# A change to a kernel

A Trainium2 kernel in Tile. Each change is traced through the code before it is run; then its result is given, and at the end why.

## The reference

~~~python
import numpy as np
import jax
import jax.numpy as jnp
def _softmax(x, axis=-1):
    return jax.nn.softmax(x, axis=axis)
def _gelu(x):
    return jax.nn.gelu(x, approximate=True)
def _silu(x):
    return jax.nn.silu(x)
def _sigmoid(x):
    return jax.nn.sigmoid(x)
def _layernorm(x, axis=-1, eps=1e-05):
    m = jnp.mean(x, axis=axis, keepdims=True)
    v = jnp.var(x, axis=axis, keepdims=True)
    return (x - m) / jnp.sqrt(v + eps)
def _scatter_add(tgt, idx, src, axis=0):
    return tgt.at[idx].add(src)
def _segment_sum(src, seg, n):
    return jax.ops.segment_sum(src, seg, n)
kernel_name = 'mk_sandwich_d1_jaxref_r8_c21502'
def setup_inputs(seed: int=0):
    np.random.seed(seed)
    _w = jnp.asarray
    def _L0_attn_setup():
        import jax, jax.numpy as jnp
        import numpy as np
        Q_DIM = 512
        N_HEADS = 32
        HEAD_DIM = 128
        INNER = N_HEADS * HEAD_DIM
        EPS = 1e-06
        def rms_norm(x, w):
            xf = x.astype(jnp.float32)
            var = jnp.mean(xf * xf, axis=-1, keepdims=True)
            return (w.astype(jnp.float32) * xf * jax.lax.rsqrt(var + EPS)).astype(x.dtype)
        key = jax.random.key(seed)
        ks = jax.random.split(key, 12)
        s = 1.0 / np.sqrt(Q_DIM)
        return {'hidden_states': jax.random.normal(ks[0], (2, 256, Q_DIM), dtype=jnp.float32), 'Wq': jax.random.normal(ks[1], (Q_DIM, INNER), dtype=jnp.float32) * s, 'bq': jnp.zeros((INNER,), dtype=jnp.float32), 'Wk': jax.random.normal(ks[2], (Q_DIM, INNER), dtype=jnp.float32) * s, 'bk': jnp.zeros((INNER,), dtype=jnp.float32), 'Wv': jax.random.normal(ks[3], (Q_DIM, INNER), dtype=jnp.float32) * s, 'bv': jnp.zeros((INNER,), dtype=jnp.float32), 'Wo': jax.random.normal(ks[4], (INNER, Q_DIM), dtype=jnp.float32) * s, 'bo': jnp.zeros((Q_DIM,), dtype=jnp.float32), 'gq': jnp.ones((INNER,), dtype=jnp.float32), 'gk': jnp.ones((INNER,), dtype=jnp.float32)}
    _L0_attn_in = _L0_attn_setup()
    def _L0_ffn_setup():
        import jax, jax.numpy as jnp
        import numpy as np
        MAX_THRESHOLD = 1.0 / 8.0
        SCALING = 32.0 / 16.0
        key = jax.random.key(seed)
        ks = jax.random.split(key, 8)
        B_, S, D, O, E, R = (4, 256, 512, 512, 8, 16)
        sd = 1.0 / np.sqrt(D)
        return {'x': jax.random.normal(ks[0], (B_, S, D), jnp.float32), 'W_base': jax.random.normal(ks[1], (O, D), jnp.float32) * sd, 'b_base': jax.random.normal(ks[2], (O,), jnp.float32) * 0.01, 'W_gate': jax.random.normal(ks[3], (E, D), jnp.float32) * sd, 'W_thr': jax.random.normal(ks[4], (1, D), jnp.float32) * sd, 'b_thr': jax.random.normal(ks[5], (1,), jnp.float32) * 0.01, 'A': jax.random.normal(ks[6], (E, R, D), jnp.float32) * sd, 'B': jax.random.normal(ks[7], (O,), jnp.float32)[None, :, None] * jnp.zeros((E, O, R), jnp.float32) + jax.random.normal(jax.random.fold_in(key, 7), (E, O, R), jnp.float32) * (1.0 / np.sqrt(R))}
    _L0_ffn_in = _L0_ffn_setup()
    _d = {'L0_attn_hidden_states': _L0_attn_in['hidden_states'], 'L0_attn_Wq': _L0_attn_in['Wq'], 'L0_attn_bq': _L0_attn_in['bq'], 'L0_attn_Wk': _L0_attn_in['Wk'], 'L0_attn_bk': _L0_attn_in['bk'], 'L0_attn_Wv': _L0_attn_in['Wv'], 'L0_attn_bv': _L0_attn_in['bv'], 'L0_attn_Wo': _L0_attn_in['Wo'], 'L0_attn_bo': _L0_attn_in['bo'], 'L0_attn_gq': _L0_attn_in['gq'], 'L0_attn_gk': _L0_attn_in['gk'], 'L0_ffn_W_base': _L0_ffn_in['W_base'], 'L0_ffn_b_base': _L0_ffn_in['b_base'], 'L0_ffn_W_gate': _L0_ffn_in['W_gate'], 'L0_ffn_W_thr': _L0_ffn_in['W_thr'], 'L0_ffn_b_thr': _L0_ffn_in['b_thr'], 'L0_ffn_A': _L0_ffn_in['A'], 'L0_ffn_B': _L0_ffn_in['B']}
    _x0 = _d['L0_attn_hidden_states']
    _d['L0_attn_hidden_states'] = jax.random.normal(jax.random.fold_in(jax.random.key(seed), 1), (2, 512, 512), dtype=_x0.dtype)
    del _x0
    return _d
def reference(L0_attn_hidden_states, L0_attn_Wq, L0_attn_bq, L0_attn_Wk, L0_attn_bk, L0_attn_Wv, L0_attn_bv, L0_attn_Wo, L0_attn_bo, L0_attn_gq, L0_attn_gk, L0_ffn_W_base, L0_ffn_b_base, L0_ffn_W_gate, L0_ffn_W_thr, L0_ffn_b_thr, L0_ffn_A, L0_ffn_B):
    def _L0_attn_ref(hidden_states, Wq, bq, Wk, bk, Wv, bv, Wo, bo, gq, gk):
        import jax, jax.numpy as jnp
        import numpy as np
        Q_DIM = 512
        N_HEADS = 32
        HEAD_DIM = 128
        INNER = N_HEADS * HEAD_DIM
        EPS = 1e-06
        def rms_norm(x, w):
            xf = x.astype(jnp.float32)
            var = jnp.mean(xf * xf, axis=-1, keepdims=True)
            return (w.astype(jnp.float32) * xf * jax.lax.rsqrt(var + EPS)).astype(x.dtype)
        B, S, _ = hidden_states.shape
        q = hidden_states @ Wq + bq
        k = hidden_states @ Wk + bk
        v = hidden_states @ Wv + bv
        q = rms_norm(q, gq)
        k = rms_norm(k, gk)
        q = q.reshape(B, S, N_HEADS, HEAD_DIM).transpose(0, 2, 1, 3)
        k = k.reshape(B, S, N_HEADS, HEAD_DIM).transpose(0, 2, 1, 3)
        v = v.reshape(B, S, N_HEADS, HEAD_DIM).transpose(0, 2, 1, 3)
        scale = 1.0 / np.sqrt(HEAD_DIM)
        attn = jnp.einsum('bhqd,bhkd->bhqk', q.astype(jnp.float32), k.astype(jnp.float32)) * scale
        attn = jax.nn.softmax(attn, axis=-1)
        out = jnp.einsum('bhqk,bhkd->bhqd', attn, v.astype(jnp.float32))
        out = out.transpose(0, 2, 1, 3).reshape(B, S, INNER).astype(hidden_states.dtype)
        return out @ Wo + bo
    def _L0_ffn_ref(x, W_base, b_base, W_gate, W_thr, b_thr, A, B):
        import jax, jax.numpy as jnp
        import numpy as np
        MAX_THRESHOLD = 1.0 / 8.0
        SCALING = 32.0 / 16.0
        base = jnp.einsum('bsd,od->bso', x, W_base) + b_base
        D = x.shape[-1]
        xf = x.reshape(-1, D)
        gate_logits = jax.nn.softmax(xf @ W_gate.T, axis=-1)
        thresholds = jax.nn.sigmoid(xf @ W_thr.T + b_thr) * MAX_THRESHOLD
        adapted = gate_logits - thresholds
        selected = (adapted >= 0).astype(x.dtype)
        weights = adapted * selected
        wsum = jnp.sum(weights, axis=-1, keepdims=True)
        wsum = jnp.where(wsum == 0, jnp.ones_like(wsum), wsum)
        weights = weights / wsum
        h = jnp.einsum('nd,erd->ner', xf, A)
        moe = jnp.einsum('ner,ne,eor->no', h, weights, B) * SCALING
        out = base + moe.reshape(base.shape)
        return out
    x = L0_attn_hidden_states
    x = x + _layernorm(_L0_attn_ref(_layernorm(x, axis=-1), L0_attn_Wq, L0_attn_bq, L0_attn_Wk, L0_attn_bk, L0_attn_Wv, L0_attn_bv, L0_attn_Wo, L0_attn_bo, L0_attn_gq, L0_attn_gk), axis=-1)
    x = x + _layernorm(_L0_ffn_ref(_layernorm(x, axis=-1), L0_ffn_W_base, L0_ffn_b_base, L0_ffn_W_gate, L0_ffn_W_thr, L0_ffn_b_thr, L0_ffn_A, L0_ffn_B), axis=-1)
    return x
_drawn_inputs = setup_inputs
def setup_inputs(seed=0):
    import zlib
    import numpy as np
    out = dict(_drawn_inputs(seed))
    spreads = {'L0_attn_bq': (0.0, 0.1),
     'L0_attn_bk': (0.0, 0.8),
     'L0_attn_bv': (0.0, 0.1),
     'L0_attn_bo': (0.0, 0.1),
     'L0_attn_gq': (1.0, 0.2),
     'L0_attn_gk': (1.0, 0.2)}
    factors = {'L0_ffn_b_base': 8.0}
    for name, (base, spread) in spreads.items():
        noise = np.random.default_rng([zlib.crc32(name.encode()), seed]).standard_normal(out[name].shape)
        drawn = base * np.exp(spread * noise) if base else spread * noise
        out[name] = jnp.asarray(drawn.astype(out[name].dtype))
    for name, factor in factors.items():
        out[name] = (out[name] * factor).astype(out[name].dtype)
    return out
~~~

## The kernel

This version passes the check below.

~~~python
from contextlib import ExitStack
import concourse.bass as bass
import concourse.tile as tile
from concourse import mybir
from concourse.bass import ts
from concourse.bass_isa import ReduceOp
from concourse._compat import with_exitstack
F32 = mybir.dt.float32
AF = mybir.ActivationFunctionType
ALU = mybir.AluOpType
AX = mybir.AxisListType
P = 128
S = 512
D = 512
H = 32
INNER = H * P
NT = S // P
NK = D // P
GH = 4
E, R = 8, 16
ET = mybir.EngineType
BANKS = (("ps", ("ps", "ps", "ps")), ("o", ("aux", "aux")), ("aux", ("ps", "aux", "aux")))
IN_ORDER = {ET.PE, ET.DVE, ET.Activation, ET.Pool}
LN_EPS = 1e-5
RMS_EPS = 1e-6
@with_exitstack
def kernel_body(ctx: ExitStack, tc: tile.TileContext, x, wq, wk, wv, wo, vecs, rows, wbase, gates, bexp, out):
    nc = tc.nc
    B = x.shape[0]
    N = H * B
    const = ctx.enter_context(tc.tile_pool(name="const", bufs=1))
    xpool = ctx.enter_context(tc.tile_pool(name="xpool", bufs=B * NT // 2))
    npool = ctx.enter_context(tc.tile_pool(name="npool", bufs=B * NK))
    ypool = ctx.enter_context(tc.tile_pool(name="ypool", bufs=6))
    upool = ctx.enter_context(tc.tile_pool(name="upool", bufs=7))
    vpool = ctx.enter_context(tc.tile_pool(name="vpool", bufs=4))
    qpool = ctx.enter_context(tc.tile_pool(name="qpool", bufs=5))
    kpool = ctx.enter_context(tc.tile_pool(name="kpool", bufs=5))
    opool = ctx.enter_context(tc.tile_pool(name="opool", bufs=16))
    spool = ctx.enter_context(tc.tile_pool(name="spool", bufs=3))
    tmp = ctx.enter_context(tc.tile_pool(name="tmp", bufs=4))
    wpool = ctx.enter_context(tc.tile_pool(name="wpool", bufs=2))
    hpool = ctx.enter_context(tc.tile_pool(name="hpool", bufs=3))
    gpool = ctx.enter_context(tc.tile_pool(name="gpool", bufs=2))
    small = ctx.enter_context(tc.tile_pool(name="small", bufs=4))
    psum = ctx.enter_context(tc.tile_pool(name="psum", bufs=4, space=bass.MemoryType.PSUM))
    dram = ctx.enter_context(tc.tile_pool(name="dram", bufs=1, space=bass.MemoryType.DRAM))
    def tt(name):
        return tmp.tile([P, 512], F32, tag="tmp", name=name)
    def wide(name):
        return spool.tile([P, NT, 512], F32, tag="wide", name=name)
    turn_of = [0]
    def pt(name, tag=None):
        if tag is None:
            tag = ("ps", "aux")[turn_of[0] % 2]
            turn_of[0] += 1
        return psum.tile([P, 512], F32, tag=tag, name=name)
    def load_x(b, name):
        halves = [xpool.tile([P, 2, D], F32, tag="x", name=f"{name}{b}_{u}") for u in range(NT // 2)]
        xts = [halves[t // 2][:, t % 2, :] for t in range(NT)]
        for t in range(NT):
            (nc.sync, nc.scalar)[b].dma_start(out=xts[t], in_=x[b, ts(t, P), :])
        return xts
    def load_w(src, name):
        w = wpool.tile([P, 4, 512], F32, tag="w", name=name)
        nc.sync.dma_start(out=w, in_=src.rearrange("(c p) f -> p c f", p=P))
        return w
    xs = [load_x(b, "x") for b in range(B)]
    wq0 = load_w(wq[:, ts(0, GH * P)], "w_q0")
    ones = const.tile([P, P], F32, tag="ones", name="ones")
    nc.vector.memset(ones, 1.0)
    epst = const.tile([P, 3], F32, tag="epst", name="epst")
    nc.gpsimd.memset(epst[:, 0:1], LN_EPS)
    nc.gpsimd.memset(epst[:, 1:2], RMS_EPS)
    nc.gpsimd.memset(epst[:, 2:3], P * RMS_EPS)
    root = const.tile([P, 1], F32, tag="root", name="root")
    nc.scalar.activation(root, epst[:, 0:1], AF.Sqrt)
    count = tt("count")
    nc.vector.tensor_tensor_scan(count[:, 0:32], ones[:, 0:32], ones[:, 0:32], 0.0, ALU.add, ALU.mult)
    nc.vector.transpose(count[:, 32:64], count[:, 0:32])
    same = const.tile([P, 4, 32], F32, tag="same", name="same")
    nc.vector.tensor_tensor(
        same,
        count[:, 0:32].unsqueeze(1).to_broadcast([P, 4, 32]),
        count[:, 32:64].unsqueeze(1).to_broadcast([P, 4, 32]),
        ALU.is_equal,
    )
    ident = const.tile([P, P], F32, tag="ident", name="ident")
    nc.vector.memset(ident, 0.0)
    for i in range(4):
        nc.vector.tensor_copy(ident[ts(i, 32), ts(i, 32)], same[ts(i, 32), i, :])
    vec = const.tile([P, 5, H], F32, tag="vec", name="vec")
    nc.sync.dma_start(out=vec, in_=vecs)
    bq, bk, bv = (vec[:, i, :] for i in range(3))
    row = const.tile([P, 2 * D + 1], F32, tag="row", name="row")
    bo_b, bbase_b, bthr = row[:, 0:D], row[:, D : 2 * D], row[:, 2 * D : 2 * D + 1]
    nbthr = const.tile([P, 1], F32, tag="nbthr", name="nbthr")
    def norms(srcs, name):
        waiting = []
        def ready():
            i, mv, rs = waiting.pop(0)
            nc.vector.reciprocal(rs, rs)
            shift = small.tile([P, 1], F32, tag="shift", name=f"shift_{name}_{i}")
            nc.vector.scalar_tensor_tensor(shift, mv[:, 0:1], -1.0, rs, ALU.mult, ALU.mult)
            return i, rs, shift
        for i, src in enumerate(srcs):
            st = small.tile([P, 6], F32, tag="st", name=f"st_{name}_{i}")
            mv = small.tile([P, 2], F32, tag="mv", name=f"mv_{name}_{i}")
            nc.vector.bn_stats(st, src)
            nc.vector.bn_aggr(mv, st)
            rs = small.tile([P, 1], F32, tag="rs", name=f"rs_{name}_{i}")
            nc.scalar.activation(rs, mv[:, 1:2], AF.Sqrt, bias=epst[:, 0:1], scale=1.0)
            waiting.append((i, mv, rs))
            if i > 0:
                yield ready()
        yield ready()
    def norm_transposed(tiles, name, tag):
        n = wide(f"n_{name}")
        pss = [pt(f"nt_{name}_{c}", tag) for c in range(NK)]
        for i, rs, shift in norms(tiles, name):
            nc.scalar.activation(n[:, i, :], tiles[i], AF.Identity, bias=shift, scale=rs)
            for c in range(NK):
                nc.tensor.transpose(pss[c][:, ts(i, P)], n[:, i, ts(c, P)], ident)
        def tiles_of():
            outs = []
            for c in range(NK):
                o = npool.tile([P, 512], F32, tag="nT", name=f"nT_{name}_{c}")
                if c % 2 == 0:
                    nc.vector.tensor_copy(o, pss[c])
                else:
                    nc.scalar.copy(o, pss[c])
                outs.append(o)
            return outs
        return tiles_of
    def token_sums(xTs):
        (b11, b21), (b12, b22) = ((xT[0:2], xT[2:4]) for xT in xTs)
        t1, t2, t3, t4 = (xpool.tile([P, 2, 512], F32, tag="x", name=f"t{i + 1}") for i in range(4))
        for c in range(2):
            nc.vector.tensor_tensor(t1[:, c], b12[c], b11[c], ALU.subtract)
            nc.vector.tensor_tensor(t2[:, c], b22[c], t1[:, c], ALU.subtract)
            nc.vector.tensor_tensor(t3[:, c], b22[c], b12[c], ALU.subtract)
            nc.vector.tensor_tensor(t4[:, c], b21[c], t2[:, c], ALU.subtract)
        return [[t[:, c] for c in range(2)] for t in (t1, t2, t3, t4)]
    def weight_sums(w, name):
        a11, a12, a21, a22 = w[:, 0:2, 0:256], w[:, 2:4, 0:256], w[:, 0:2, 256:512], w[:, 2:4, 256:512]
        pairs = [vpool.tile([P, 4, 256], F32, tag="v", name=f"s{i}_{name}") for i in range(2)]
        s1, s2, s3, s4 = out = [t[:, i : i + 2] for t in pairs for i in (0, 2)]
        nc.gpsimd.tensor_tensor(s1, a21, a22, ALU.add)
        nc.gpsimd.tensor_tensor(s2, s1, a11, ALU.subtract)
        nc.gpsimd.tensor_tensor(s3, a11, a21, ALU.subtract)
        nc.gpsimd.tensor_tensor(s4, a12, s2, ALU.subtract)
        return [a11, a12, a22] + out
    def project(xTs, sums, w_src, bias, step, name, pools, keep, accs, parts, between=lambda: None):
        G = H // GH
        begun = set()
        parts = {0: parts}
        opened = {}
        two = range(2)
        def load_next(g):
            if g < G:
                parts[g] = weight_sums(load_w(w_src[:, ts(g, GH * P)], f"w_{name}{g}"), f"{name}{g}")
        def product(g, i, a, x, j, tag=None):
            ps = pt(f"p{i}_{name}{g}_{j}", tag)
            for c in range(2):
                nc.tensor.matmul(ps, a[:, c, ts(j, P)], x[c], start=(c == 0), stop=(c == 1))
            return ps
        def column(v, g, j):
            return v[:, g * GH + j : g * GH + j + 1]
        def tile_of(what, g, j):
            return opool.tile([P, 512], F32, tag="o", name=f"{what}_{name}{g}_{j}")
        def head(g, b, j):
            pool, tag = pools[j // 2 if len(pools) > 1 else 0]
            return pool.tile([P, 512], F32, tag=tag, name=f"{name}{b}_{g * GH + j}")
        def keep_it(o, g, b, j):
            h = g * GH + j
            if b not in begun:
                begun.add(b)
                nc.scalar.activation(accs[b], o, AF.Square)
            else:
                sq = tt(f"sq_{name}{b}_{h}")
                nc.scalar.activation(sq, o, AF.Square)
                nc.gpsimd.tensor_tensor(accs[b], accs[b], sq, ALU.add)
            nc.sync.dma_start(out=keep[b, h], in_=o)
        def open_chunk(g, tag=None):
            a11, a12 = parts[g][0:2]
            ps1 = [product(g, 1, a11, xTs[0][0:2], j, tag) for j in two]
            ps2 = [product(g, 2, a12, xTs[0][2:4], j, tag) for j in two]
            u1 = opened[g] = [tile_of("u1", g, j) for j in two]
            def leave():
                for j in two:
                    nc.scalar.activation(u1[j], ps1[j], AF.Identity, bias=column(bias, g, j), scale=1.0)
                for j in two:
                    o = head(g, 0, j)
                    nc.vector.tensor_tensor(o, ps2[j], u1[j], ALU.add)
                    keep_it(o, g, 0, j)
            return leave
        if len(xTs) < B:
            load_next(1)
            leave = open_chunk(0, "ps")
            second = norm_transposed(xs[1], "a1", "aux")
            leave()
            xTs.append(second())
            leave = open_chunk(1, "ps")
            sums.extend(token_sums(xTs))
            leave()
        t1, t2, t3, t4 = sums
        for g in range(G):
            if g + 1 not in parts:
                load_next(g + 1)
            a11, a12, a22, s1, s2, s3, s4 = parts.pop(g)
            if g not in opened:
                parts[g] = (a11, a12)
                open_chunk(g)()
                del parts[g]
            u1 = opened.pop(g)
            between()
            u2 = [tile_of("u2", g, j) for j in two]
            for j in two:
                ps = product(g, 6, s2, t2, j)
                nc.vector.tensor_tensor(u2[j], ps, u1[j], ALU.add)
            between()
            u3 = [tile_of("u3", g, j) for j in two]
            for j in two:
                ps = product(g, 7, s3, t3, j)
                nc.vector.scalar_tensor_tensor(u3[j], ps, column(step, g, j), u2[j], ALU.add, ALU.add)
            between()
            for j in two:
                ps = product(g, 4, a22, t4, j)
                o = head(g, 0, j + 2)
                nc.vector.tensor_tensor(o, ps, u3[j], ALU.add)
                keep_it(o, g, 0, j + 2)
            between()
            for j in two:
                ps = product(g, 5, s1, t1, j)
                o = head(g, 1, j + 2)
                nc.vector.tensor_tensor(o, ps, u3[j], ALU.add)
                nc.vector.tensor_tensor(u2[j], ps, u2[j], ALU.add)
                keep_it(o, g, 1, j + 2)
            between()
            for j in two:
                ps = product(g, 3, s4, xTs[1][2:4], j)
                o = head(g, 1, j)
                nc.vector.tensor_tensor(o, ps, u2[j], ALU.add)
                keep_it(o, g, 1, j)
            yield g
    def attention():
        xTs = [norm_transposed(xs[0], "a0", "aux")()]
        gqk = const.tile([P, H], F32, tag="gqk", name="gqk")
        rqs = [ypool.tile([P, 512], F32, tag="y", name=f"rq{b}") for b in range(B)]
        rks = [const.tile([P, NT], F32, tag=f"rk{b}", name=f"rk{b}") for b in range(B)]
        keptq = dram.tile([B, H, P, 512], F32, tag="q", name="keptq")
        keptk = dram.tile([B, H, P, 512], F32, tag="k", name="keptk")
        G = GH * B
        NG = H // GH
        accq = [ypool.tile([P, 512], F32, tag="y", name=f"accq{b}") for b in range(B)]
        acck = [ypool.tile([P, 512], F32, tag="y", name=f"acck{b}") for b in range(B)]
        steps = const.tile([P, 2, H], F32, tag="steps", name="steps")
        keptw = dram.tile([NG // 2, 4, 2, P, 512], F32, tag="w", name="keptw")
        wvq = wv.rearrange("(k c p) (q f) -> k c p q f", p=P, c=2, f=512)
        def value_sums(p, c):
            a11, a12, a21, a22 = ws = [kpool.tile([P, 512], F32, tag="k", name=f"a{i}_v{p}_{c}") for i in range(4)]
            for w, (q, k) in zip(ws, ((0, 0), (0, 1), (1, 0), (1, 1))):
                nc.sync.dma_start(out=w, in_=wvq[k, c, :, 2 * p + q, :])
            s1, s3, s4 = a22, a21, a12
            s2 = kpool.tile([P, 512], F32, tag="k", name=f"s2_v{p}_{c}")
            nc.gpsimd.tensor_tensor(s1, a21, a22, ALU.add)
            nc.gpsimd.tensor_tensor(s2, s1, a11, ALU.subtract)
            nc.gpsimd.tensor_tensor(s3, a11, a21, ALU.subtract)
            nc.gpsimd.tensor_tensor(s4, a12, s2, ALU.subtract)
            for i, w in enumerate((s1, s2, s3, s4)):
                nc.sync.dma_start(out=keptw[p, i, c], in_=w)
        WG = NG - 2
        keptwo = dram.tile([WG, 2, P, 2, 512], F32, tag="wo", name="keptwo")
        woq = wo.rearrange("(g j k p) f -> g k p j f", j=2, k=2, p=P)
        wo_halves = {}
        def load_halves(g):
            pool, tag = ((hpool, "h"), (gpool, "g"))[g % 2]
            wo_halves[g] = [pool.tile([P, 2, 512], F32, tag=tag, name=f"wo{g}_{k}") for k in range(2)]
            for k in range(2):
                nc.sync.dma_start(out=wo_halves[g][k], in_=woq[g, k])
        def output_sums(g):
            of = wo_halves[g]
            (b11, b12), (b21, b22) = ([w[:, :, ts(e, 256)] for e in range(2)] for w in of)
            nc.vector.tensor_tensor(b11, b12, b11, ALU.subtract)
            nc.vector.tensor_tensor(b12, b22, b12, ALU.subtract)
            nc.vector.tensor_tensor(b22, b22, b11, ALU.subtract)
            nc.vector.tensor_tensor(b21, b22, b21, ALU.subtract)
            for k in range(2):
                nc.sync.dma_start(out=keptwo[g, k], in_=of[k])
        keptqs = dram.tile([B, H, P, 512], F32, tag="qs", name="keptqs")
        scale_steps = []
        def scale_some():
            for _ in range(2):
                if scale_steps:
                    scale_steps.pop(0)()
        def scalings():
            fours = {}
            def four_of(n):
                g, b = divmod(n, B)
                q4 = fours[n] = wide(f"q4_{b}_{g}")
                nc.sync.dma_start(out=q4, in_=keptq[b, ts(g, GH)].rearrange("h p f -> p h f"))
            def scaled(n, j):
                g, b = divmod(n, B)
                q, h = fours[n][:, j, :], g * GH + j
                nc.vector.scalar_tensor_tensor(q, q, gqk[:, h : h + 1], rqs[b], ALU.mult, ALU.mult)
                nc.sync.dma_start(out=keptqs[b, h], in_=q)
                if j == GH - 1 and n + 3 < NG * B:
                    four_of(n + 3)
            for n in range(3):
                four_of(n)
            return [lambda n=n, j=j: scaled(n, j) for n in range(NG * B) for j in range(GH)]
        for i in range(2):
            of, to = (v.rearrange("p (g j) -> p g j", j=GH) for v in (vec[:, i, :], steps[:, i, :]))
            nc.vector.tensor_tensor(to[:, :, 0:2], of[:, :, 2:4], of[:, :, 0:2], ALU.subtract)
        sums4 = []
        for g in project(xTs, sums4, wq, bq, steps[:, 0, :], "q", [(qpool, "q")], keptq, accq, weight_sums(wq0, "q0")):
            if g == 0:
                nc.sync.dma_start(out=row, in_=rows.partition_broadcast(P))
            if g == 2:
                nc.vector.tensor_scalar(nbthr, bthr, -1.0, None, ALU.mult)
                nc.vector.tensor_tensor(gqk, vec[:, 3, :], vec[:, 4, :], ALU.mult)
            if g == NG - 2:
                k_parts = weight_sums(load_w(wk[:, ts(0, GH * P)], "w_k0"), "k0")
            value_sums(g // 2, g % 2)
            if 0 < g <= WG:
                output_sums(g - 1)
            if g < WG:
                load_halves(g)
        for g in project(xTs, sums4, wk, bk, steps[:, 1, :], "k", [(kpool, "k"), (upool, "u")], keptk, acck, k_parts, between=scale_some):
            if g == 0:
                for b in range(B):
                    ssq = pt(f"ssq{b}")
                    nc.tensor.matmul(ssq, ones, accq[b], start=True, stop=True)
                    nc.scalar.activation(rqs[b], ssq, AF.Sqrt, bias=epst[:, 1:2], scale=1.0 / INNER)
                    nc.vector.reciprocal(rqs[b], rqs[b])
                scale_steps.extend(scalings())
        def key_scales(b):
            ssk = pt(f"ssk{b}")
            for t in range(NT):
                nc.tensor.matmul(ssk[:, t : t + 1], acck[b][:, ts(t, P)], ones[:, 0:1], start=True, stop=True)
            nc.scalar.activation(rks[b], ssk[:, 0:NT], AF.Sqrt, bias=epst[:, 2:3], scale=float(P) / INNER)
            nc.vector.reciprocal(rks[b], rks[b])
        vs, wos = {}, {}
        def load_wo(g):
            wos[g] = []
            for k in range(2):
                w = hpool.tile([P, 2, 512], F32, tag="h", name=f"wo{g}_{k}")
                nc.sync.dma_start(out=w, in_=wo[ts(2 * g + k, 2 * P), :].rearrange("(j p) f -> p j f", p=P))
                wos[g] += [w[:, j, :] for j in range(2)]
        keptv = dram.tile([B, H // GH, NT, P, 512], F32, tag="v", name="keptv")
        def values():
            t1, t2, t3, t4 = sums4
            (b11, b21), (_, b22) = ((xT[0:2], xT[2:4]) for xT in xTs)
            def weights(p, i):
                w = hpool.tile([P, 2, 512], F32, tag="h", name=f"w{i}_v{p}")
                if i in (1, 2, 4):
                    q, k = ((0, 0), (0, 1), None, (1, 1))[i - 1]
                    nc.sync.dma_start(out=w, in_=wvq[k, :, :, 2 * p + q, :].rearrange("c p f -> p c f"))
                else:
                    nc.sync.dma_start(out=w, in_=keptw[p, {5: 0, 6: 1, 7: 2, 3: 3}[i]].rearrange("c p f -> p c f"))
                return w
            order = ((1, b11), (2, b21), (6, t2), (7, t3), (4, t4), (5, t1), (3, b22))
            todo = [(p, tiles, i, x) for p in range(NG // 2) for tiles in ((0, 1), (2, 3)) for i, x in order]
            ws = [weights(p, i) for p, _, i, _ in todo[0:2]]
            u1, u2, u3 = {}, {}, {}
            for n, (p, tiles, i, x) in enumerate(todo):
                w = ws.pop(0)
                if n + 2 < len(todo):
                    ws.append(weights(todo[n + 2][0], todo[n + 2][2]))
                for t in tiles:
                    ps = bank("aux")
                    for c in range(2):
                        nc.tensor.matmul(ps, x[c][:, ts(t, P)], w[:, c, :], start=(c == 0), stop=(c == 1))
                    def tile_of(what):
                        return upool.tile([P, 512], F32, tag="u", name=f"{what}_v{p}_{t}")
                    def exits(i=i, p=p, t=t, ps=ps, tile_of=tile_of):
                        def keep(b, half, u):
                            o = tile_of(f"o{b}{half}")
                            nc.vector.tensor_tensor(o, ps, u, ALU.add)
                            nc.sync.dma_start(out=keptv[b, 2 * p + half, t], in_=o)
                        if i == 1:
                            u1[t] = tile_of("u1")
                            nc.scalar.copy(u1[t], ps)
                        elif i == 2:
                            keep(0, 0, u1[t])
                        elif i == 6:
                            u2[t] = u1[t]
                            nc.vector.tensor_tensor(u2[t], ps, u1[t], ALU.add)
                        elif i == 7:
                            u3[t] = tile_of("u3")
                            nc.vector.tensor_tensor(u3[t], ps, u2[t], ALU.add)
                        elif i == 4:
                            keep(0, 1, u3[t])
                        elif i == 5:
                            keep(1, 1, u3[t])
                            nc.vector.tensor_tensor(u2[t], ps, u2[t], ALU.add)
                        else:
                            keep(1, 0, u2[t])
                    yield exits
        def fetch_v(b, c):
            v = vpool.tile([P, NT, 256], F32, tag="v", name=f"v{b}_{c}")
            src = keptv[b, c // 2].rearrange("t p f -> p t f")
            nc.sync.dma_start(out=v, in_=src[:, :, ts(c % 2, 256)])
            vs[b, c] = v
        qs, kk = {}, {}
        def fetch(i):
            h, b = divmod(i, B)
            k = kpool.tile([P, 512], F32, tag="k", name=f"kh{b}_{h}")
            nc.sync.dma_start(out=k, in_=keptk[b, h])
            q = qpool.tile([P, 512], F32, tag="q", name=f"qh{b}_{h}")
            nc.sync.dma_start(out=q, in_=keptqs[b, h])
            qs[i], kk[i] = q, k
        ss, ms = {}, {}
        banks = {tag: [pt(f"{tag}_{n}", of) for n, of in enumerate(tags)] for tag, tags in BANKS}
        pending = []
        def bank(tag):
            tile = banks[tag].pop(0)
            banks[tag].append(tile)
            while any(of is tile for of, _ in pending):
                pending.pop(0)[1]()
            return tile
        def leaves(work):
            pending.append((banks["aux"][-1], work))
        def scores(i):
            h, b = divmod(i, B)
            s = wide(f"s{b}_{h}")
            for k in range(NT):
                ps = bank("ps")
                nc.tensor.matmul(ps, kk[i][:, ts(k, P)], qs[i], start=True, stop=True)
                nc.scalar.activation(s[:, k, :], ps, AF.Copy, scale=rks[b][:, k : k + 1])
            ss[i] = s
        def top_of(i):
            if i == N:
                return
            s = ss[i]
            m = spool.tile([P, 2, 512], F32, tag="m", name=f"m{i}", bufs=1)
            nc.vector.tensor_tensor(m, s[:, 0:2, :], s[:, 2:4, :], ALU.max)
            nc.vector.tensor_tensor(m[:, 0, :], m[:, 0, :], m[:, 1, :], ALU.max)
            ms[i] = tt(f"top{i}")
            nc.gpsimd.partition_all_reduce(ms[i], m[:, 0, :], P, ReduceOp.max)
        def sums(i, part):
            quarters = small.tile([P, NT, 16], F32, tag="quarters", name=f"quarters{i}")
            nc.vector.tensor_reduce(
                quarters.rearrange("p k j -> p (k j)"),
                ss[i].rearrange("p k (j r) -> p (k j) r", r=32),
                AX.X,
                ALU.add,
                apply_transpose=True,
            )
            nc.vector.tensor_reduce(part, quarters.rearrange("p k j -> p j k"), AX.X, ALU.add)
        def reciprocals(turns, part):
            n = len(turns)
            psd = bank("aux")[:, 0 : n * 16]
            nc.tensor.matmul(
                psd, same.rearrange("p i c -> p (i c)"), part.rearrange("p n j -> p (n j)"), start=True, stop=True
            )
            inv = small.tile([P, 2, 16], F32, tag="inv", name=f"inv{turns[0]}")[:, 0:n]
            nc.vector.reciprocal(inv.rearrange("p n j -> p (n j)"), psd)
            for k, i in enumerate(turns):
                r = tt(f"r{i}")
                nc.vector.transpose(
                    r.rearrange("p (j c) -> p j c", c=32), inv[:, k].unsqueeze(2).to_broadcast([P, 16, 32])
                )
                yield i, r
        def below_top(i):
            s, top = ss[i], ms[i]
            nc.vector.tensor_tensor(s, s, top.unsqueeze(1).to_broadcast([P, NT, 512]), ALU.subtract)
        def exponentials(i):
            nc.scalar.activation(ss[i], ss[i], AF.Exp)
        os, left_of = {}, {}
        def weighted(i):
            h, b = divmod(i, B)
            c, j = divmod(h, 2)
            po = bank("o")
            for k in range(NT):
                nc.tensor.matmul(po, vs[b, c][:, k, ts(j, P)], ss[i][:, k, :], start=(k == 0), stop=(k == NT - 1))
            pos[i] = po
        pos = {}
        def divided(i, r):
            h, b = divmod(i, B)
            po = pos.pop(i)
            o = opool.tile([P, 512], F32, tag="o", name=f"oh{b}_{h}")
            nc.vector.tensor_tensor(o, po, r, ALU.mult)
            nc.scalar.activation(o, o, AF.Identity, bias=bv[:, h : h + 1], scale=1.0)
            os[b, h] = o
            if (b, h % 2) != (1, 0):
                left_of[{(0, 0): 1, (0, 1): 2, (1, 1): 4}[b, h % 2], h // 2] = o
        two_halves = [wpool.tile([P, 4, 512], F32, tag="w", name=f"acc{n}") for n in range(2)]
        accs = [t[:, n, :] for t in two_halves for n in range(4)]
        accs += [ypool.tile([P, 512], F32, tag="y", name=f"acc_y{n}") for n in range(6)]
        accs = [a.rearrange("p (t e) -> p t e", t=2) for a in accs]
        acc = {i + 1: accs[2 * i : 2 * i + 2] for i in range(7)}
        right_of = {}
        def head_sums(c):
            def tile_of(i):
                return opool.tile([P, 512], F32, tag="o", name=f"s{i}_o{c}")
            a11, a12, a21, a22 = (os[b, 2 * c + k] for b in range(B) for k in range(2))
            s3 = tile_of(3)
            nc.vector.tensor_tensor(s3, a11, a21, ALU.subtract)
            nc.vector.tensor_tensor(a21, a21, a22, ALU.add)
            left_of.update({(5, c): a21, (7, c): s3})
            yield
            s2, s4 = tile_of(2), tile_of(4)
            nc.vector.tensor_tensor(s2, a21, a11, ALU.subtract)
            nc.vector.tensor_tensor(s4, a12, s2, ALU.subtract)
            left_of.update({(3, c): s4, (6, c): s2})
            yield
        product_order = (1, 2, 4, 5, 7, 6, 3)
        def load_right(g, n):
            w = gpool.tile([P, 2, 512], F32, tag="g", name=f"wr{g}_{n}")
            for half, i in enumerate(product_order[2 * n : 2 * n + 2]):
                k, e = {1: (0, 0), 2: (1, 0), 3: (1, 1), 4: (1, 0), 5: (0, 0), 6: (1, 1), 7: (0, 1)}[i]
                src = (woq if i <= 3 else keptwo)[g, k]
                nc.sync.dma_start(out=w[:, half, :].rearrange("p (j f) -> p j f", j=2), in_=src[:, :, ts(e, 256)])
                right_of[i, g] = w[:, half, :].rearrange("p (j f) -> p j f", j=2)
        def through_wo(g, i, u):
            ps = bank("aux").rearrange("p (t e) -> p t e", t=2)
            for t in range(2):
                for j in range(2):
                    a = left_of[i, 2 * g + j][:, ts(2 * u + t, P)]
                    nc.tensor.matmul(ps[:, t, :], a, right_of[i, g][:, j, :], start=(j == 0), stop=(j == 1))
            to = acc[i][u]
            def add():
                if g > 0:
                    new = upool.tile([P, 512], F32, tag="u", name=f"w{i}_{g}_{u}").rearrange("p (t e) -> p t e", t=2)
                    nc.scalar.copy(new, ps)
                    nc.gpsimd.dma_start(out=to, in_=new, accum_op=ALU.add)
                elif i in bias_of:
                    nc.vector.tensor_tensor(to, ps, bias_of[i].unsqueeze(1).to_broadcast([P, 2, 256]), ALU.add)
                else:
                    nc.scalar.copy(to, ps)
            return add
        bias_of = {1: bo_b[:, 0:256], 5: bo_b[:, 256:512]}
        nc.vector.tensor_tensor(bias_of[5], bias_of[5], bias_of[1], ALU.subtract)
        y_pairs = {}
        def combined(u):
            for b in range(B):
                y_pairs[b, u] = xpool.tile([P, 2, 512], F32, tag="x", name=f"y{b}_{u}")
            a1, a2, a3, a4, a5, a6, a7 = (acc[i + 1][u] for i in range(7))
            (c11, c12), (c21, c22) = ([y_pairs[b, u][:, :, ts(e, 256)] for e in range(2)] for b in range(B))
            for out, p, q, op in (
                (c11, a1, a2, ALU.add),
                (a6, a1, a6, ALU.add),
                (a7, a6, a7, ALU.add),
                (a6, a6, a5, ALU.add),
                (c12, a6, a3, ALU.add),
                (c21, a7, a4, ALU.subtract),
                (c22, a7, a5, ALU.add),
            ):
                yield lambda out=out, p=p, q=q, op=op: nc.vector.tensor_tensor(out, p, q, op)
        def y_tile(b, t):
            return y_pairs[b, t // 2][:, t % 2, :]
        def outward(g, b, t, tag=None):
            ps = pt(f"psy{b}_{g}_{t}", tag) if tag else bank("aux")
            for j in range(GH):
                o = os[b, g * GH + j]
                nc.tensor.matmul(ps, o[:, ts(t, P)], wos[g][j], start=(j == 0), stop=(j == GH - 1))
            return lambda: nc.vector.tensor_tensor(y_tile(b, t), ps, y_tile(b, t), ALU.add)
        wo_tasks = {i: [] for i in range(N + 1)}
        for g in range(WG):
            for k in range(14):
                wo_tasks[G * (g + 1) + k * G // 14].append(
                    lambda g=g, k=k: through_wo(g, product_order[k // 2], k % 2)
                )
        last = N - G
        for b, t, n in [(b, t, n) for n, (b, t) in enumerate((b, 2 * u + t) for u in range(2) for b in range(B) for t in range(2))]:
            wo_tasks[last + n + 1].append(lambda b=b, t=t: outward(WG, b, t))
        v_steps = values()
        for n in range(28):
            next(v_steps)()
            if n in (2, 4):
                key_scales(n // 2 - 1)
            if n == 12:
                for i in range(3):
                    fetch(i)
            if n == 18:
                scores(0)
                top_of(0)
        for c in range(2):
            for b in range(B):
                fetch_v(b, c)
        combining = []
        left = 28 * (NG // 2 - 1)
        for i in range(N):
            g, n = divmod(i, G)
            if i + 3 < N:
                fetch(i + 3)
            c, n4 = divmod(i, 2 * B)
            if 2 <= n4 and 0 < c < H // 2 - 1:
                fetch_v(n4 - 2, c + 1)
            if g >= WG and n == 6:
                load_wo(g)
            if g < WG and n == 7:
                for k in range(2):
                    load_right(g, k)
            if 0 < g <= WG and n in (2, 4):
                load_right(g - 1, 1 + n // 2)
            if n == 0 and g > WG:
                combining = [step for u in range(2) for step in combined(u)]
            if i % 2 == 1:
                part = small.tile([P, 2, 16], F32, tag="part", name=f"part{i}")
            if i > 0:
                sums(i - 1, part[:, (i - 1) % 2])
            below_top(i)
            if i + 1 < N:
                scores(i + 1)
            exponentials(i)
            if i > 0 and i % 2 == 0 or i == N - 1:
                turns = (i - 2, i - 1) if i % 2 == 0 else (i - 1,)
                for turn, r in reciprocals(turns, part[:, 0 : len(turns)]):
                    divided(turn, r)
            want = 28 * (i + 1) // G if i < G else 28 + 56 * (i + 1 - G) // (5 * G - 4)
            while left and 84 - left < want:
                leaves(next(v_steps))
                left -= 1
            for task in wo_tasks[i]:
                leaves(task())
            top_of(i + 1)
            if n4 == 1:
                of_pair = head_sums(c - 1)
            if n4 % 2 == 1 and 0 < c <= 2 * WG:
                next(of_pair)
            for _ in range(3):
                if combining:
                    combining.pop(0)()
            while len(pending) > (len(wo_tasks[i]) if i >= last else 0):
                pending.pop(0)[1]()
            weighted(i)
        for task in wo_tasks[N]:
            leaves(task())
        sums(N - 1, part[:, 1])
        while pending:
            pending.pop(0)[1]()
        for turn, r in reciprocals((N - 1,), part[:, 1:2]):
            divided(turn, r)
        again = [[kpool.tile([P, 512], F32, tag="k", name=f"xr{b}_{t}") for t in range(NT)] for b in range(B)]
        for b in range(B):
            for t in range(NT):
                nc.sync.dma_start(out=again[b][t], in_=x[b, ts(t, P), :])
        wb = load_w(wbase, "wb")
        bexp_sb = gpool.tile([P, 2, 512], F32, tag="g", name="bexp_sb")[:, 0, :]
        gate_sb = gpool.tile([P, 1024], F32, tag="g", name="gate_sb")[:, 0 : NK * (E * R + E + 1)].rearrange(
            "p (c f) -> p c f", c=NK
        )
        nc.sync.dma_start(out=gate_sb, in_=gates.rearrange("(c p) f -> p c f", p=P))
        nc.sync.dma_start(out=bexp_sb, in_=bexp)
        x2s = [[y_tile(b, t) for t in range(NT)] for b in range(B)]
        first, second = (Ffn(b, x2s[b], wb, gate_sb, bexp_sb) for b in range(B))
        adds = [[outward(NG - 1, b, t, ("ps", "aux")[b]) for t in range(NT)] for b in range(B)]
        for add in adds[0]:
            add()
        residual(again[0], x2s[0], "r0")
        first.norm()
        first.turn()
        first.gate_products()
        for add in adds[1]:
            add()
        residual(again[1], x2s[1], "r1")
        first.base(range(NT))
        second.norm()
        first.gates()
        second.turn()
        first.hidden()
        second.gate_products()
        first.experts(range(NT))
        first_z = list(first.z())
        second.gates()
        second.base(range(2))
        second.hidden()
        second.base(range(2, 3))
        second.experts(range(3))
        second.base(range(3, NT))
        second.experts(range(3, NT))
        first.finish(first_z)
        second.finish(second.z(), direct=(NT - 1,))
    def residual(xts, ys, name):
        waiting = []
        def add():
            i, rs = waiting.pop(0)
            nc.vector.scalar_tensor_tensor(ys[i], ys[i], rs, xts[i], ALU.mult, ALU.add)
        for i, rs, shift in norms(ys, name):
            nc.scalar.activation(xts[i], xts[i], AF.Identity, bias=shift, scale=1.0)
            if waiting:
                add()
            waiting.append((i, rs))
        add()
    class Ffn:
        def __init__(self, b, xs, w, gate_sb, bexp_sb):
            self.b, self.xs, self.w, self.gate_sb, self.bexp_sb = b, xs, w, gate_sb, bexp_sb
            self.pss = {}
        def norm(self):
            self.turned = norm_transposed(self.xs, f"f{self.b}", "ps")
        def turn(self):
            self.xT = self.turned()
        def gate_products(self):
            b, W = self.b, E * R + E + 1
            self.hs = wide(f"hs{b}")[:, :, 0:W]
            for u in range(NT // 2):
                ps = pt(f"hg{b}_{u}", "ps")[:, 0 : 2 * W].rearrange("p (t f) -> p t f", t=2)
                for t in range(2):
                    for c in range(NK):
                        x = self.xT[c][:, ts(2 * u + t, P)]
                        nc.tensor.matmul(ps[:, t, :], x, self.gate_sb[:, c, :], start=(c == 0), stop=(c == NK - 1))
                nc.scalar.copy(self.hs[:, ts(u, 2), :], ps)
        def base(self, tiles):
            for t in tiles:
                ps = self.pss[t] = pt(f"f{self.b}_{t}", "aux")
                for c in range(NK):
                    nc.tensor.matmul(ps, self.xT[c][:, ts(t, P)], self.w[:, c, :], start=(c == 0), stop=False)
        def gates(self):
            b, hs = self.b, self.hs
            def sm(name, n=NT):
                return small.tile([P, n], F32, tag=name, name=f"{name}{b}", bufs=1)
            def per_token(v):
                return v.unsqueeze(2).to_broadcast([P, NT, E])
            gl = hs[:, :, E * R : E * R + E]
            mx = sm("gmx")
            nc.vector.tensor_reduce(mx, gl, AX.X, ALU.max)
            ew = small.tile([P, NT, E], F32, tag="ew", name=f"ew{b}", bufs=1)
            nc.vector.tensor_tensor(ew, gl, per_token(mx), ALU.subtract)
            nc.scalar.activation(ew, ew, AF.Exp)
            thr = sm("thr")
            nc.scalar.activation(thr, hs[:, :, E * R + E], AF.Exp, bias=nbthr, scale=-1.0)
            nc.vector.tensor_scalar(thr, thr, 8.0, 8.0, ALU.mult, ALU.add)
            nc.vector.reciprocal(thr, thr)
            se = sm("gse")
            nc.vector.tensor_reduce(se, ew, AX.X, ALU.add)
            nc.vector.reciprocal(se, se)
            nc.vector.tensor_tensor(ew, ew, per_token(se), ALU.mult)
            nc.vector.tensor_tensor(ew, ew, per_token(thr), ALU.subtract)
            nc.vector.tensor_scalar(ew, ew, 0.0, None, ALU.max)
            ws = sm("gws")
            nc.vector.tensor_reduce(ws, ew, AX.X, ALU.add)
            iz = sm("giz")
            nc.vector.tensor_scalar(iz, ws, 0.0, None, ALU.is_equal)
            nc.vector.tensor_tensor(ws, ws, iz, ALU.add)
            nc.vector.reciprocal(ws, ws)
            nc.vector.tensor_scalar(ws, ws, 2.0, None, ALU.mult)
            nc.vector.tensor_tensor(ew, ew, per_token(ws), ALU.mult)
            self.hws = []
            for t in range(NT):
                hw = tt(f"hw{b}_{t}")
                nc.vector.tensor_tensor(
                    hw[:, 0 : E * R].rearrange("p (e r) -> p e r", r=R),
                    hs[:, t, 0 : E * R].rearrange("p (e r) -> p e r", r=R),
                    ew[:, t, :].unsqueeze(2).to_broadcast([P, E, R]),
                    ALU.mult,
                )
                self.hws.append(hw)
        def hidden(self):
            pst = pt(f"hT{self.b}", "ps")
            for t in range(NT):
                nc.tensor.transpose(pst[:, ts(t, P)], self.hws[t][:, 0:P], ident)
            self.hT = opool.tile([P, 512], F32, tag="o", name=f"hwT{self.b}")
            nc.scalar.copy(self.hT, pst)
        def experts(self, tiles):
            for t in tiles:
                nc.tensor.matmul(self.pss[t], self.hT[:, ts(t, P)], self.bexp_sb, start=False, stop=True)
        def z(self):
            for t in range(NT):
                z = opool.tile([P, 512], F32, tag="o", name=f"z{self.b}_{t}")
                nc.vector.tensor_tensor(z, self.pss[t], bbase_b, ALU.add)
                yield z
        def finish(self, zs, direct=()):
            got = []
            def coming():
                for z in zs:
                    got.append(z)
                    yield z
            for t, rs, shift in norms(coming(), f"z{self.b}"):
                z, x2 = got[t], self.xs[t]
                if t in direct:
                    nc.scalar.activation(x2, x2, AF.Identity, bias=shift, scale=1.0)
                    nc.vector.scalar_tensor_tensor(z, z, rs, x2, ALU.mult, ALU.add)
                else:
                    nc.scalar.activation(z, z, AF.Identity, bias=shift, scale=rs)
                    nc.gpsimd.tensor_tensor(z, z, x2, ALU.add)
                nc.sync.dma_start(out=out[self.b, ts(t, P), :], in_=z)
    with tc.manual_schedule(engines=IN_ORDER):
        attention()
def kernel(
    L0_attn_hidden_states, L0_attn_Wq, L0_attn_bq, L0_attn_Wk, L0_attn_bk, L0_attn_Wv, L0_attn_bv, L0_attn_Wo,
    L0_attn_bo, L0_attn_gq, L0_attn_gk, L0_ffn_W_base, L0_ffn_b_base, L0_ffn_W_gate, L0_ffn_W_thr, L0_ffn_b_thr,
    L0_ffn_A, L0_ffn_B,
):
    import numpy as np
    import concourse.bacc as bacc
    from concourse.bass_utils import run_bass_kernel_spmd
    head_vectors = [L0_attn_bq, L0_attn_bk, L0_attn_bv, L0_attn_gq, L0_attn_gk]
    arrays = {
        "x": L0_attn_hidden_states,
        "wq": L0_attn_Wq,
        "wk": L0_attn_Wk,
        "wv": L0_attn_Wv,
        "wo": L0_attn_Wo,
        "vecs": np.stack([np.asarray(v).reshape(H, P).T for v in head_vectors], axis=1),
        "rows": np.concatenate([np.asarray(v).reshape(-1) for v in (L0_attn_bo, L0_ffn_b_base, L0_ffn_b_thr)]),
        "wbase": np.asarray(L0_ffn_W_base).T,
        "gates": np.concatenate(
            [np.asarray(L0_ffn_A).reshape(E * R, D), np.asarray(L0_ffn_W_gate), np.asarray(L0_ffn_W_thr)], axis=0
        ).T,
        "bexp": np.asarray(L0_ffn_B).transpose(0, 2, 1).reshape(E * R, D),
    }
    arrays = {f"in_{k}": np.ascontiguousarray(v) for k, v in arrays.items()}
    shape = arrays["in_x"].shape
    nc = bacc.Bacc("TRN2", target_bir_lowering=False, num_devices=1)
    args = [nc.dram_tensor(k, v.shape, mybir.dt.from_np(v.dtype), kind="ExternalInput").ap() for k, v in arrays.items()]
    args.append(nc.dram_tensor("out", shape, F32, kind="ExternalOutput").ap())
    with tile.TileContext(nc) as tc:
        kernel_body(tc, *args)
    r = run_bass_kernel_spmd(nc, [arrays], core_ids=[0])
    return r.results[0]["out"]
~~~

## The check

Each version is built for the chip and then run in the instruction-level simulator with its race detector on. The run must end, and the outputs must be finite and agree with the reference within bounds. A version can fail by a data race, a semaphore race, a deadlock, NaN or inf, wrong values, a read of memory that it has not written, or a refusal by the build. The simulator fills memory that was never written with NaN and refuses most reads of bytes that still belong to an earlier tile. Tile gives a tile its slot at its first write; tiles of one tag take their slots in the order in which the code first writes them, while other ready work may be reordered; a deadlock over slots is found when the kernel is built.

## Change 1, to the kernel above

~~~diff
--- before.py
+++ after.py
@@ -332,8 +332,13 @@
                     ssq = pt(f"ssq{b}")
                     nc.tensor.matmul(ssq, ones, accq[b], start=True, stop=True)
                     nc.scalar.activation(rqs[b], ssq, AF.Sqrt, bias=epst[:, 1:2], scale=1.0 / INNER)
-                    nc.vector.reciprocal(rqs[b], rqs[b])
+                for t in range(NT):
+                    for b in range(B):
+                        of = rqs[b][:, ts(t, P)]
+                        scale_steps.append(lambda of=of: nc.vector.reciprocal(of, of))
                 scale_steps.extend(scalings())
+        while scale_steps:
+            scale_some()
         def key_scales(b):
             ssk = pt(f"ssk{b}")
             for t in range(NT):
~~~

### Trace

1. The hunk removes the full-width `nc.vector.reciprocal(rqs[b], rqs[b])` at g == 0 of the K loop. It queues eight closures over `rqs[b][:, ts(t, P)]` ahead of `scalings()`. It also adds a `while scale_steps: scale_some()` drain after the K loop. Touched: the two `rqs` tiles (ypool tag "y"), the `scale_steps` list, DVE order, and indirectly the `q4` tiles (tag "wide", three slots) and `keptqs`. No new tile, bank or explicit semaphore appears.

2. Is the inner loop inside the right block? The `for t` loop stands level with the preceding `for b`, inside `if g == 0`. Both Sqrt activations are therefore issued before the list is built, and each closure only issues when popped. The lambda binds `of=of`, so late binding cannot make all eight act on the last slice. The slices are columns 0:128, 128:256, 256:384 and 384:512 of each tile: 4 x 128 = 512, each exactly once, so no half stays an un-inverted root and none is inverted twice.

3. Do the new names clobber anything? `t`, `b` and `of` become locals of `attention`. The earlier `of, to` pair has been consumed by its own loop. `output_sums` has its own `of`, and the generator in `bank` and the comprehension for `banks` have their own scopes. `key_scales` and `values` bind their own `t`. Nothing reads the changed outer names.

4. When are the closures popped? `project` calls `between()` five times per group, and `scale_some` pops two. During K group 0 the list is empty, since it is filled after `yield 0`. In group 1, call 1 pops t=0 for b=0,1; call 2 pops t=1; call 3 pops t=2; call 4 pops t=3. Call 5 pops `scaled(0,0)` and `scaled(0,1)`. All eight reciprocals thus precede the first read of `rqs[0]`, and `rqs[1]` is first read by `scaled(4 // GH, 0)`, that is n=1, in group 2.

5. Does the count fit? `scalings()` returns 8 x 2 x 4 = 64 steps. The total is 72. Groups 1 to 7 pop 7 x 5 x 2 = 70, where 64 fitted before. The last two, `scaled(15,2)` and `scaled(15,3)`, would be lost without the drain, leaving `keptqs[1, 30]` and `keptqs[1, 31]` unwritten. The new `while` pops both in one call, and a further test finds the list empty. It sits after the K loop and before the first `next(v_steps)` and the first `fetch`, so every `keptqs` write is traced before any read.

6. Can the "wide" slots jam? `four_of(0..2)` is still called when `scalings()` runs and fills the three slots. The slots of `n_a0` and `n_a1` have no later accessors. `scaled(n,3)` traces its final store before `four_of(n+3)`. Middle trip: `scaled(6,3)` is list step 8+27=35, popped in group 4, and then requests `q4` number 9 in the slot of number 6. The last request, number 15, comes at step 8+51=59, in group 6. `scores(0)` requests the next "wide" tile at value step 18, after the drain, and waits only on earlier-traced work.

7. Can moving the reciprocals close a cycle under in-order engines? A reciprocal waits for its ACT Sqrt, which waits for the PE matmul on `accq[b]`; both were traced at g == 0. The ACT and PE instructions of group 1 do not need the reciprocal. DVE neighbours are the `u2`, `u3` and head adds, which wait for products traced earlier. `ssq` banks are released after the Sqrt, which is still where it was, so PSUM tags see no longer lifetime.

8. Is same-engine read-after-write safe? The Trainium skill (VectorE page) warns that DVE order alone does not protect a following read, and that the DRAIN is no fence. Here `rqs[b]` is a tracked tile: `scaled` reads the full tile and overlaps all four slice writes, so dependency tracking generates its waits. The Sqrt writer also overlaps each slice, covering the cross-engine edge. The instructions are not in a critical section.

9. Does the lifetime of `rqs` hurt tag "y"? Six slots carry `rq0/1`, `accq0/1` and `acck0/1`. The `acc_y` tiles are first written by `through_wo` tasks in the head loop, long after the drain's last read of `rqs[1]`. The slots free without a cycle.

10. Are the operands legal? Each is an fp32 [128,128] SBUF slice with equal input and output, element-aligned, a column subset of the earlier legal operand. Values are elementwise identical.

11. Weighing: no fault was met. The riskiest access is the read of `rqs[b]` in `scaled`, closed by the eight appends standing before `scale_steps.extend(scalings())` with first-in-first-out `pop(0)`. The leftover two steps are closed by the drain loop. The forecast is a pass.

Verdict before the run: it passes the check (chance of passing: 96 in 100).

### Result

The version passed the check. It also gave the right result on a Trainium2 chip.

## Why change 1 passed

A near version produced NaN or inf:

~~~text
NonfiniteError: keptqs_227 has 65536 nan elements, 100%
~~~

From that version to this one:

~~~diff
--- before.py
+++ after.py
@@ -338,4 +338,6 @@
                         scale_steps.append(lambda of=of: nc.vector.reciprocal(of, of))
                 scale_steps.extend(scalings())
+        while scale_steps:
+            scale_some()
         def key_scales(b):
             ssk = pt(f"ssk{b}")
~~~

Eight reciprocal closures now stand before `scale_steps.extend(scalings())`, so the list holds 8 + 64 = 72 steps. It starts filling only at K group 0, after that group's `between()` calls. Groups 1 to 7 then pop 7 x 5 x 2 = 70. Before the change 64 steps fitted. The two left over are `scaled(15, 2)` and `scaled(15, 3)`, which store `keptqs[1, 30]` and `keptqs[1, 31]`.

The drain `while scale_steps: scale_some()` issues both before `fetch` first reads `keptqs`. Without it those stores are never traced, so no semaphore could help. The near version lacks exactly these lines, and its run reports 65536 nan elements in `keptqs_227`. That is 128 x 512, one head tile, all of it unwritten. Likely it is the load of `keptqs[1, 30]`, the first of the two that `fetch` reads; the message gives no index.

The other risk is order. `scale_steps.pop(0)` takes the list from the front, so all eight slices of `rqs` are inverted in group 1 before `scaled(0, 0)`, and `of=of` binds each slice. The rule that each step must be popped comes from the code; the NaN fill of unwritten memory comes from the stated check.

The trace in hindsight. The forecast was right. Step 5 decided it: 72 steps against 70 pops, with the two lost ones named and the drain placed before the first `fetch`. The near version's message agrees with that count, being one unwritten 128 x 512 tile. Step 4 holds on recount: list steps 8 and 9 are the first two scalings, still in group 1, and step 12 reads `rqs[1]` in group 2. In step 6, steps 35 and 59, counted from 0, fall in groups 4 and 6. The pass settles for the simulator the doubts over "wide" and "y" slots and over a cycle in the in-order engines; the chip run gave the right result as well.

To carry over. When steps are added to a list that a fixed number of calls empties, count the steps against the pops, and check that a drain stands before the first read of what the last steps write.
